# A change to a kernel

A Trainium2 kernel in raw Bass. Each change is traced through the code before it is run; then its result is given, and at the end why.

## The inputs

From the reference program:

~~~python
kernel_name = 'mk_flamingo_gated_d1_seqx_r4_4439c9'
~~~

The reference program's inputs, by name, type and shape:

~~~text
x: float32 [4, 512, 512]
ctx_2048: float32 [4, 512, 512]
g_xattn: float32 [1]
g_ffn: float32 [1]
L0_ffn_Wa: float32 [512, 1536]
L0_ffn_Wp: float32 [512, 512]
L0_ffn_w_std: float32 [16]
L0_ffn_w_rec: float32 [16]
~~~

## The kernel

This version passes the check below. Parts that the changes do not touch are left out, as marked.

~~~python
import concourse.bass as bass
from concourse import mybir
from concourse.alu_op_type import AluOpType as ALU
from contextlib import ExitStack
FP32 = mybir.dt.float32
FP32R = mybir.dt.float32r
BF16 = mybir.dt.bfloat16
U16 = mybir.dt.uint16
U32 = mybir.dt.uint32
ACT = mybir.ActivationFunctionType
AX = mybir.AxisListType
B, T, C = 4, 512, 512
H, D, R = 16, 32, 8
DS = D - R
P = 128
PV_ROWS = 64 + D + 1
NT = T // P
NK = C // P
# ... lines 19 to 22 left out
FP8_MAX, ACT_EPS, W_EPS, LN_EPS = 448.0, 1e-4, 1e-6, 1e-5
MAGIC, MIN_NORMAL, EXPONENT_BITS = 1.5 * 2.0 ** 20, 2.0 ** -6, 0x7F80
MAX_UNITS = [[(3, 0)], [(2, 0), (0, 384)], [(1, 0)]]
EXP_UNITS = [[(0, 0)], [(1, 0), (3, 384)], [(2, 0)]]
PROB_COL = [0, 512, 1024, 896]
# ... lines 28 to 41 stand in the diff
    ["Q3", "", "", ""],
    ["K3", "", "", "Y0"],
    ["Y1", "", "", ""],
    ["Y2", "", "", "Y3"],
    ["Y4", "", "", ""],
# ... lines 47 to 58 stand in the diff
    def __call__(self, ins, wait=lambda eng, sem, count: eng.wait_ge(sem, count)):
        self.n += 1
        ins.then_inc(self.sem, 1)
        wait(self.eng, self.sem, self.base + self.n)
    def at(self, base):
        self.base, self.n = base, 0
def flamingo_block(nc, x, ctx, g_xattn, g_ffn, wa, wp, w_std, w_rec, out):
    es = ExitStack()
    with es:
        def sb(name, shape, dt=FP32):
            return es.enter_context(nc.sbuf_tensor(name, shape, dt))
        def pb(name, dt=FP32):
            return es.enter_context(nc.psum_tensor(name, [P, 512], dt))
        def sem(name):
            return es.enter_context(nc.semaphore(name))
# ... lines 74 to 81 left out
        x_all = sb("x_all", [P, 2, NT, C])
        ctx_raw = sb("ctx_raw", [P, NT, C])
        tile_buf = sb("tile_buf", [P, 4, C])
# ... lines 85 to 88 left out
        values = sb("values", [P, T])
        def magic(n, k):
# ... lines 91 to 97 stand in the diff
        gates = sb("gates", [P, 2])
        wsr = sb("wsr", [P, 2, H])
        root_col = sb("root_col", [2 * H, 1])
        wsr_root = sb("wsr_root", [P, 2, H])
        neg_half = sb("neg_half", [P, NT])
# ... lines 103 to 107 left out
        tails = [x_all[:, 1, 1 + 2 * (i // 2), 256 * (i % 2):256 * (i % 2) + 2 * H * R]
                 .rearrange("p (q h e) -> p q h e", q=2, h=H) for i in range(NK)]
        late_raw = qk_hi[:].bitcast(FP32).rearrange("p g w t -> p (g w t)")[:, 0:NF]
# ... lines 111 to 123 stand in the diff
        max_bank = [pb("max_bank0"), pb("max_bank1")]
        exp_bank = [pb("exp_bank0"), pb("exp_bank1")]
        pv_bank = pb("pv_bank")
        turn_bank = pb("turn_bank")
# ... lines 128 to 138 left out
        s_wscaled = sem("s_wscaled")
        s_whi = sem("s_whi")
# ... lines 141 to 150 stand in the diff
        s_xscale = sem("s_xscale")
        s_scaled = sem("s_scaled")
# ... lines 153 to 158 stand in the diff
        s_cross, s_x1 = sem("s_cross"), sem("s_x1")
        s_qk, s_qkhi, s_qklo = sem("s_qk"), sem("s_qkhi"), sem("s_qklo")
# ... lines 161 to 177 left out
        def wait_apart(eng, sem, count):
            if not isinstance(count, int):
# ... lines 180 to 190 stand in the diff
        def first_bank(p):
            return (turn_bank, exp_bank[0])[p % 2]
        block = es.enter_context(nc.Block())
        @block.sync
        def _(sp):
# ... lines 196 to 198 left out
            def load_tiles(n, parity):
                for i in range(NT):
                    sp.dma_start(x_all[:, parity, i, :], x_v[n, i, :, :]).then_inc(s_xload[i], 16)
            def load_ctx(n):
                for i in range(NT):
# ... lines 204 to 208 left out
                    sp.dma_start(dst, src).then_inc(s_ctxload[i], 16)
            def stack(n, u, first=False):
# ... lines 211 to 213 left out
                for dst, w, parts in ((q_stack, 0, (qk_hi, qk_lo, qk_hi)), (k_stack, 1, (qk_hi, qk_hi, qk_lo))):
                    wait_apart(sp, s_qklo, 8 * n + 2 * g + w + 1)
                    for j in range(2):
                        rows = slice(D * (2 * (u % 2) + j), D * (2 * (u % 2) + j) + D)
                        for a, part in enumerate(parts):
                            sp.dma_start(dst[D * a:D * a + D, s, j, :].bitcast(FP32),
                                         part[rows, g % 2, w, :].bitcast(FP32)).then_inc(s_stack[s], 16)
# ... lines 221 to 223 left out
            for k in range(NK):
                sp.dma_start(raw_w[k], wa_v[:, k, :]).then_inc(s_wload[k], 16)
            sp.wait_ge(s_scaled, NT)
            load_ctx(1)
            sp.wait_ge(s_wvlo, NK)
            sp.dma_start(raw_wp, wp.rearrange("(k p) c -> p k c", p=P)).then_inc(s_wload[NK], 16)
            for u in range(SLOTS):
                stack(0, u, first=True)
            def body(b, more, ctx_more):
                if more:
                    for i in range(NT):
                        if isinstance(b, int):
                            dst, src = x_all[:, (b + 1) % 2, i, :], x_v[b + 1, i, :, :]
                        else:
                            dst = x_all[:, bass.ds((b + 1) % 2, 1), i, :]
                            src = x_v[bass.ds(b + 1, 1), i, :, :].rearrange("a p c -> p a c")
                        sp.dma_start(dst, src).then_inc(s_xload[i], 16)
# ... lines 241 to 247 stand in the diff
                        stack(b + 1, u)
                for done in () if late_output(b) else (B - 2, b) if isinstance(b, int) else (b,):
                    for i in range(NT):
                        wait_apart(sp, s_outt, FIRST_OUT + NT * done + i + 1)
                        if isinstance(done, int):
                            dst, src = out_v[done, i, :, :], x_all[:, done % 2, i, :]
                        else:
                            dst = out_v[bass.ds(done, 1), i, :, :].rearrange("a p c -> p a c")
                            src = x_all[:, bass.ds(done % 2, 1), i, :]
                        sp.dma_start(dst, src).then_inc(s_store, 16)
                if not late_output(b):
                    wait_apart(sp, s_store, 16 * NT * b + 16 * NT)
# ... lines 260 to 264 left out
        def _(pool):
            chain = Chain(pool, s_pool)
            pool.memset(neg_half[:], -0.5).then_inc(s_begun, 1)
# ... lines 268 to 276 left out
            pool.memset(k_stack[96:97, :, :, :].bitcast(FP32), 1.0).then_inc(s_const, 1)
            pool.wait_ge(s_const, 3)
# ... lines 279 to 295 stand in the diff
                return scales.unsqueeze(2).broadcast_to([P, NK, P])
            def scale_up(n, k):
                buf = tile_buf[:, k % 4, :]
# ... lines 299 to 304 stand in the diff
                    src, up = buf, x_up[:, k - NT, :]
                pool.tensor_tensor(blocks(buf), blocks(src), spread(up), ALU.mult).then_inc(s_scaled, 1)
            def quantise(n, k):
                buf = tile_buf[:, k % 4, :]
                pool.wait_ge(s_magic, 8 * n + k + 1)
                chain(pool.tensor_tensor(buf, buf, magic(n, k), ALU.add))
                pool.tensor_tensor(buf, buf, magic(n, k), ALU.subtract).then_inc(s_round, 1)
            def zero_future(b, u, j):
# ... lines 313 to 317 left out
                last = pool.affine_select(out=fourth, in_=fourth, compare_op=ALU.is_ge, fill=0.0,
                                          base=0, pattern=[[1, P]], channel_multiplier=-1)
                if j:
                    last.then_inc(s_causal, 1)
            def weight_lo(k):
# ... lines 323 to 325 left out
                hi = w_hi[:, k, :].bitcast(FP32)
# ... lines 327 to 330 left out
                pool.tensor_tensor(qk[:, :, DS:D], tail.rearrange("p q h e -> p (q h) e"),
                                   qk_h[:, :, DS:D], ALU.subtract).then_inc(s_wlo, 1)
            def weight_lo_v(k):
# ... lines 334 to 343 stand in the diff
                chain(pool.tensor_tensor(buf, buf, magic(0, NT + i), ALU.add))
                pool.tensor_tensor(buf, buf, magic(0, NT + i), ALU.subtract).then_inc(s_round, 1)
            inv_std1(0)
# ... lines 347 to 363 stand in the diff
            weight_lo(1)
            inv_std2(0, 0)
            weight_lo(2)
            inv_std2(0, 1)
# ... lines 368 to 400 stand in the diff
            def split_product(dst, l_hi, l_lo, r_hi, r_lo, done):
                for k in range(NK):
                    pe.matmul(dst, l_hi(k), r_hi(k), start=(k == 0), stop=False)
                    pe.matmul(dst, l_hi(k), r_lo(k), start=False, stop=False)
                    last = pe.matmul(dst, l_lo(k), r_hi(k), start=False, stop=(k == NK - 1))
                last.then_inc(done, 1)
            def turn(src, done, bank=turn_bank):
# ... lines 408 to 413 stand in the diff
                return lambda k: t[:, k, lo:lo + n]
            def side(kind, i, n, more, first=False):
                if kind in "WX":
                    k = i + (NT if kind == "X" else 0)
                    pe.wait_ge(s_quant, 8 * n + k + 1)
                    if k:
                        pe.wait_ge(s_tlo, 12 * n + k)
                    turn(tile_buf[:, k % 4, :], s_turn)
                elif kind == "H":
# ... lines 423 to 428 stand in the diff
                    elif not first:
                        pe.wait_ge(s_qklo, 8 * n - 1 + i)
                    pe.wait_ge(s_tlo, NT + 1 + i if first else 12 * n + NT + i + 1)
                    split_product(mm_bank[i % 2][:], rows_of(xt_hi, i), rows_of(xt_lo, i),
                                  cols_of(wt_hi, 0, C), cols_of(wt_lo, 0, C), s_cross)
                elif kind == "V":
                    if i < 2:
                        pe.wait_ge(s_qklo, 1 + i if first else 8 * n + 3 + i)
# ... lines 437 to 440 left out
                else:
                    w, g = (0 if kind in "qQ" else 1), i
                    if g == 0:
                        pe.wait_ge(s_x1, NT * n + 3 + w)
# ... lines 445 to 453 left out
                    at = C * w + P * g
                    split_product(mm_bank[w][:], cols_of(w_hi, at, P), cols_of(w_lo, at, P),
                                  cols_of(xt_hi, 0, T), cols_of(xt_lo, 0, T), s_qk)
            def scores_for_max(n, u, j, k, first=False):
# ... lines 458 to 463 left out
                for i, col in MAX_UNITS[k]:
                    width = P * (i + 1)
                    last = pe.matmul(bank[:, col:col + width], q_stack[0:96, s, j, P * i:P * i + P],
# ... lines 467 to 471 left out
            def scores_t(b, u, j, k):
# ... lines 473 to 478 left out
                for i, col in EXP_UNITS[k]:
                    last = pe.matmul(bank[:, col:col + T - P * i], k_stack[0:97, s, j, P * i:P * i + P],
                                     q_stack[0:97, s, j, P * i:T], start=True, stop=True)
                last.then_inc(s_st, 1)
            def weighted_values(b, u):
# ... lines 484 to 488 left out
                for m in range(NT):
                    for j in range(2):
                        last = pe.matmul(pv_bank[64 * j:64 * j + D + 1, P * m:T], v_aug[:, m, 2 * u + j, :],
# ... lines 492 to 494 left out
            def turn_values(b, u):
                pe.wait_ge(s_pvcopy, 8 * b + u + 1)
                for i in range(NT):
                    last = pe.transpose(pv_bank[:, P * i:P * i + PV_ROWS], values[0:PV_ROWS, P * i:P * i + P],
# ... lines 499 to 506 left out
            def out_half(b, half):
# ... lines 508 to 511 left out
                for k in (2, 3) if second else (0, 1):
# ... lines 513 to 515 left out
                    last = pe.matmul(bank, y_l, wp_hi[:, k, :], start=False, stop=(k == NK - 1))
                if second:
                    last.then_inc(s_wpmm, 1)
# ... lines 519 to 525 left out
            def late_half(half):
                b, i = B - 2, half // 2
                if half % 2 == 0 and i < 2:
                    pe.wait_ge(s_qklo, 8 * (B - 1) + 7 + i)
                elif half % 2 == 0:
                    pe.wait_ge(s_outt, FIRST_OUT + NT * b + i - 1)
# ... lines 532 to 537 stand in the diff
                if kind in "WX":
                    pe.wait_ge(s_quant, p + 1)
                else:
                    pe.wait_ge(s_hn, i + 1)
                if p >= 2:
                    pe.wait_ge(s_tlo, p - 1)
                turn(first_x[:, i, :] if kind == "X" else tile_buf[:, i, :], s_turn, first_bank(p))
                for k in {5: (0,), 6: (1,), 7: (2, 3)}.get(p, ()):
                    side("S", k, 0, True, first=True)
# ... lines 547 to 553 stand in the diff
            pe.wait_ge(s_const, 3)
# ... lines 555 to 560 left out
            side("V", 3, 0, True, first=True)
            for unit in (4, 5):
# ... lines 563 to 572 stand in the diff
                            side(kind, i, b if kind in "VQK" else b + 1, more)
                def max_pair(n, u, pair):
# ... lines 575 to 604 left out
                if more:
                    side("V", 0, n, more)
                weighted_values(b, STEPS - 1)
# ... lines 608 to 613 stand in the diff
                    max_pair(n, 0, 0)
                    side("V", 2, n, more)
                    max_pair(n, 0, 1)
# ... lines 617 to 626 stand in the diff
            act.dma_start(gates[:, 1:2], g_ffn.partition_broadcast(P)).then_inc(s_small, 16)
# ... lines 628 to 633 left out
            def turned_hi(k, n):
                act.wait_ge(s_turn, 12 * n + k + 1)
                dst = (wt_hi if k < NT else xt_hi)[:, :, P * (k % 4):P * (k % 4) + P]
                act.activation(dst, turn_bank[:].rearrange("p (k c) -> p k c", k=NK), ACT.Copy).then_inc(s_thi, 1)
            def scale_down(n, k):
                act.wait_ge(s_round, 8 * n + k + 1)
                for j in range(NK):
                    down = w_down[:, NK * k + j:NK * k + j + 1] if k < NT else x_down[:, k - NT, j:j + 1]
# ... lines 642 to 647 stand in the diff
                        act.wait_ge(s_stack[s], 192 * (2 * n + g // 2))
                act.wait_ge(s_qk, 8 * n + 2 * g + w + 1)
                act.activation(qk_hi[:, g % 2, w, :], mm_bank[w][:], ACT.Copy).then_inc(s_qkhi, 1)
            def side(kind, i, n):
                if kind in "WXH":
                    turned_hi("WXH".index(kind) * NT + i, n)
                elif kind == "V":
                    act.wait_ge(s_v, NT * n + i + 1)
                    act.activation(v_aug[:, i, :, 0:D], mm_bank[i % 2][:].rearrange("p (h d) -> p h d", h=H),
                                   ACT.Copy).then_inc(s_vcopy, 1)
                elif kind in "qkQK":
                    qk_split_hi(0 if kind in "qQ" else 1, i, n)
            def negate_max(n, u):
                s = u % SLOTS
                act.wait_ge(s_mt, 8 * n + u + 1)
                act.activation(neg_max[:], turned_max, ACT.Copy, scale=-1.0).then_inc(s_neg, 1)
# ... lines 664 to 673 left out
            def first_hi(p):
                kind, i = FIRST_TURNS[p]
                act.wait_ge(s_turn, p + 1)
                act.activation((wt_hi if kind == "W" else xt_hi)[:, :, P * i:P * i + P],
                               first_bank(p)[:].rearrange("p (k c) -> p k c", k=NK), ACT.Copy).then_inc(s_thi, 1)
            def first_down(p):
# ... lines 680 to 682 left out
                else:
                    act.wait_ge(s_round, i + 1 if kind == "W" else NT + i)
                for j in range(NK):
                    if kind == "W":
                        part, down = tile_buf[:, i, P * j:P * j + P], w_down[:, NK * i + j:NK * i + j + 1]
                    else:
                        part, down = first_x[:, i, P * j:P * j + P], x_down[:, i, j:j + 1]
                    last = act.activation(part, part, ACT.Copy, scale=down)
                last.then_inc(s_quant, 1)
            def weight_hi(k):
                act.wait_ge(s_wscaled, k + 1)
                raw = raw_w[k]
                act.activation(w_hi[:, k, 0:2 * C].rearrange("p (h e) -> p h e", e=D)[:, :, 0:DS],
                               raw[:, 0:2 * H * DS].rearrange("p (h e) -> p h e", e=DS), ACT.Copy)
                act.activation(w_hi[:, k, 0:2 * C].rearrange("p (h e) -> p h e", e=D)[:, :, DS:D],
# ... lines 698 to 703 stand in the diff
                    first_hi(p - 1)
                if p >= NT:
# ... lines 706 to 711 stand in the diff
            qk_split_hi(0, 0, 0, first=True)
            qk_split_hi(1, 0, 0, first=True)
            act.wait_ge(s_wload[NK], 16)
            act.activation(wp_hi[:], raw_wp, ACT.Copy).then_inc(s_whi, 1)
            for i in range(3):
                side("V", i, 0)
# ... lines 718 to 727 stand in the diff
                        scale_down(b + 1, k)
                def exp_pair(u, pair):
                    for unit in (2 * pair, 2 * pair + 1):
                        exponentials(b, u, unit // 3, unit % 3)
                def y_hi(i):
                    act.wait_ge(s_yt, NT * b + i + 1)
# ... lines 734 to 741 stand in the diff
                    if u:
                        copy_values(b, u - 1)
                    exp_pair(u, 0)
                    evacuate(u, 1)
                    exp_pair(u, 1)
                    evacuate(u, 2)
                    exp_pair(u, 2)
                    evacuate(u, 3)
                copy_values(b, STEPS - 1)
                if more:
                    side("V", 0, b + 1)
                    side("V", 1, b + 1)
                for i in range(3):
                    y_hi(i)
                if more:
                    side("V", 2, b + 1)
                    side("V", 3, b + 1)
                y_hi(3)
            per_batch(act, body)
# ... lines 761 to 770 stand in the diff
                                         ctx_raw[:, i, :].rearrange("p (k c) -> p k c", k=NK),
                                         AX.X, ALU.max, apply_absolute_value=True)
                if i == NT - 1:
                    last.then_inc(s_amax, 1)
            def scales(amax, up, down, eps):
                chain(dve.tensor_scalar(down, amax, eps, None, ALU.max))
# ... lines 777 to 785 stand in the diff
                if i == NT - 1:
                    chain(last, wait_apart)
# ... lines 788 to 801 stand in the diff
                if first and i == 0:
                    chain(last)
                else:
                    last.then_inc(s_xscale, 1)
            def rounding(n, k):
                dve.wait_ge(s_scaled, 8 * n + k + 1)
                m = magic(n, k)
                chain(dve.tensor_scalar(m.bitcast(U16), tile_buf[:, k % 4, :].bitcast(U16)[:, 1::2],
                                        EXPONENT_BITS, None, ALU.bitwise_and))
                dve.tensor_scalar(m, m, MIN_NORMAL, MAGIC, ALU.max, ALU.mult).then_inc(s_magic, 1)
            def turned_lo(k, n):
                dve.wait_ge(s_thi, 12 * n + k + 1)
                hi, lo = (wt_hi, wt_lo) if k < NT else (xt_hi, xt_lo)
                cols = slice(P * (k % 4), P * (k % 4) + P)
                dve.tensor_tensor(lo[:, :, cols], turn_bank[:].rearrange("p (k c) -> p k c", k=NK),
                                  hi[:, :, cols].bitcast(FP32), ALU.subtract).then_inc(s_tlo, 1)
            def residual(n, i):
                dve.wait_ge(s_cross, NT * n + i + 1)
                chain(dve.scalar_tensor_tensor(x_tile(n, i), like_x(mm_bank[i % 2][:], n), gates[:, 0:1],
# ... lines 821 to 832 stand in the diff
                                  ALU.subtract).then_inc(s_qklo, 1)
# ... lines 834 to 840 left out
            def maxima(n, u, j, k):
                unit = 3 * j + k
                wait_apart(dve, s_sm, 48 * n + 6 * u + unit + 1)
                for i, col in MAX_UNITS[k]:
                    width = P * (i + 1)
                    last = dve.tensor_tensor_reduce(max_bank[unit % 2][:, col:col + width], max_bank[unit % 2][:, col:col + width],
                                                    causal[:, T - width:T], 1.0, -3.0e38, ALU.add, ALU.max,
                                                    row_max[:, u % 2, NT * j + i:NT * j + i + 1])
                last.then_inc(s_max, 1)
            def normalise(b, u):
# ... lines 851 to 854 left out
                dve.tensor_tensor(y[:, :, 2 * D * u:2 * D * u + 2 * D].rearrange("p i (j d) -> p j i d", j=2),
                                  pv[:, :, :, 0:D], rd.unsqueeze(3).broadcast_to([P, 2, NT, D]),
# ... lines 857 to 863 stand in the diff
                chain(dve.tensor_scalar(m.bitcast(U16), first_x[:, i, :].bitcast(U16)[:, 1::2],
                                        EXPONENT_BITS, None, ALU.bitwise_and))
                return dve.tensor_scalar(m, m, MIN_NORMAL, MAGIC, ALU.max, ALU.mult)
            def first_rounding(i):
                buf = first_x[:, i, :]
                blocks = buf.rearrange("p (k c) -> p k c", k=NK)
# ... lines 870 to 872 left out
                dve.tensor_tensor(buf, buf, magic(0, NT + i), ALU.subtract).then_inc(s_xround, 1)
            def first_lo(p):
                kind, i = FIRST_TURNS[p]
                dve.wait_ge(s_thi, p + 1)
                hi, lo = (wt_hi, wt_lo) if kind == "W" else (xt_hi, xt_lo)
                cols = slice(P * i, P * i + P)
                dve.tensor_tensor(lo[:, :, cols], first_bank(p)[:].rearrange("p (k c) -> p k c", k=NK),
                                  hi[:, :, cols].bitcast(FP32), ALU.subtract).then_inc(s_tlo, 1)
            def weight_chunk(k):
# ... lines 882 to 886 left out
                for q in range(2):
                    dve.tensor_tensor(std[:, q], std[:, q],
                                      wsr_root[:, 0, :].unsqueeze(2).broadcast_to([P, H, DS]), ALU.mult)
                    last = dve.tensor_tensor(low[:, q], low[:, q],
# ... lines 891 to 896 left out
            for i in range(NT):
# ... lines 898 to 922 stand in the diff
                                    ALU.is_gt))
            dve.wait_ge(s_spread, 1)
            chain(dve.tensor_copy(wsr_root[:].rearrange("p q h -> p (q h)"), exp_bank[1][:, 0:2 * H]))
            first_magic(3).then_inc(s_magic, 1)
# ... lines 927 to 934 left out
            residual(0, 1)
# ... lines 936 to 986 stand in the diff
                def output(b, i):
                    dve.wait_ge(s_wpmm, NT * b + i + 1)
# ... lines 989 to 996 stand in the diff
                for u in range(STEPS):
# ... lines 998 to 1014 left out
                def y_lo(i):
# ... lines 1016 to 1033 stand in the diff
    import concourse.bacc as bacc
    from concourse.bass_utils import run_bass_kernel_spmd
# ... lines 1036 to 1045 left out
~~~

## The check

Each version is built for the chip and then run in the instruction-level simulator with its race detector on. The run must end, and the outputs must be finite and agree with the reference within bounds. A version can fail by a data race, a semaphore race, a deadlock, NaN or inf, wrong values, a read of memory that it has not written, or a refusal by the build. The simulator fills memory that was never written with NaN and refuses most reads of bytes that still belong to an earlier tile. The race detector takes semaphore waits and drains, with what follows from them, as order. Queue order serves between TensorE's matmuls and transposes, except in the row-tile case below; on another engine it does not order a compute instruction's write after an earlier compute instruction's read, whatever the distance. It also counts as data races, when nothing orders them, two engines on one PSUM bank and 32-partition quadrant, reads included; two matmuls from different row tiles of one tiling mode into one bank and quadrant; and two Pool instructions in which different Q7 cores both read or both write the same 16 partitions, the cores being counted from each operand's start partition. A wait on an engine's compute instruction covers its earlier compute instructions. Most reads of SBUF or PSUM bytes last written under another tensor's name are refused, padding included.

## Change 1, to the kernel above

~~~diff
--- before.py
+++ after.py
@@ -28,14 +28,14 @@
 UNIT_COL = [0, 512, 1024]
 UNIT_LEN = [512, 512, 256]
 FILL = [
-    ["Q2", "", "", "K2"],
-    ["Q3", "W0", "", "W1"],
-    ["K3", "W2", "", "W3"],
-    ["X0", "X1", "S0", ""],
-    ["S1 X2", "X3", "", "S2"],
-    ["S3", "H0", "", "H1"],
-    ["H2", "H3", "", "q0"],
-    ["k0", "", "q1", "k1"],
+    ["Q2", "W0", "", "W1"],
+    ["K2", "W2", "", "W3"],
+    ["Q3", "", "", ""],
+    ["K3", "X0", "", "X1"],
+    ["S0", "X2", "S1", "X3"],
+    ["S2", "H0", "H1", "S3"],
+    ["", "H2", "H3", "A0"],
+    ["q0", "A1", "k0", "q1 k1"],
 ]
 LAST_FILL = [
     ["Q2", "", "", "K2"],
@@ -47,12 +47,15 @@
     ["Y5", "", "", "Y6"],
     ["", "", "", "Y7"],
 ]
-DOWN = {(1, 0): [0], (1, 2): [1], (2, 0): [2], (2, 2): [3],
-        (2, 3): [4], (3, 0): [5], (3, 2): [6], (4, 0): [7]}
-DVE_CHAIN, POOL_CHAIN = 43, 11
-def pieces(u, gap, more):
+DOWN = {(0, 0): [0], (0, 2): [1], (1, 0): [2], (1, 2): [3],
+        (3, 0): [4], (3, 2): [5], (4, 0): [6], (4, 2): [7]}
+LN1 = {(1, 0): [0], (1, 1): [1], (1, 3): [2], (2, 0): [3]}
+LN2 = {(5, 0): [0, 1], (6, 0): [2, 3]}
+DVE_CHAIN, POOL_CHAIN = 40, 14
+def pieces(u, gap, more, ctx_more):
     for name in (FILL if more else LAST_FILL)[u][gap].split():
-        yield name[0], int(name[1])
+        if name[0] != "A" or ctx_more:
+            yield name[0], int(name[1])
 class Chain:
     def __init__(self, eng, sem):
         self.eng, self.sem, self.base, self.n = eng, sem, 0, 0
@@ -91,7 +94,7 @@
             if isinstance(n, int) and n == 0:
                 place = (values if k < NT else x_all[:, 1, 2, :])[:, 256 * (k % 2):256 * (k % 2) + 256]
             else:
-                place = y[:, k % 2, 256:512]
+                place = ctx_raw[:, k % NT, 0:256]
             return place.bitcast(BF16)
         ident = sb("ident", [P, P])
         causal = sb("causal", [P, T], BF16)
@@ -111,13 +114,16 @@
         raw_w = [work[:, 0:NF], work[:, NF:2 * NF], work[:, 2 * NF:3 * NF], late_raw]
         raw_wp = y[:]
         first_x = qk_lo[:].bitcast(FP32).rearrange("p g w t -> p (g w) t")
-        w_amax, w_top = sb("w_amax", [P, NT * NK]), sb("w_top", [P, NT * NK])
+        w_amax = sb("w_amax", [P, NT * NK])
+        w_top = tile_buf[0:NT * NK, 3, P:P + 1]
+        w_top_row = tile_buf[0:NT * NK, 3, 0:P]
         w_up, w_down = sb("w_up", [P, NT * NK]), sb("w_down", [P, NT * NK])
         x_amax = sb("x_amax", [P, NT, NK])
         x_up, x_down = sb("x_up", [P, NT, NK]), sb("x_down", [P, NT, NK])
         bn1, mv1 = sb("bn1", [P, NT, 6]), sb("mv1", [P, NT, 2])
         bn2, mv2 = sb("bn2", [P, NT, 6]), sb("mv2", [P, NT, 2])
         rstd1, rstd2 = sb("rstd1", [P, NT]), sb("rstd2", [P, NT])
+        shift1, shift2 = sb("shift1", [P, NT]), sb("shift2", [P, NT])
         row_max = sb("row_max", [P, 2, 8])
         neg_max = sb("neg_max", [8, P], FP32R)
         rden = sb("rden", [P, 8])
@@ -141,10 +147,13 @@
         s_wlo = sem("s_wlo")
         s_wvlo = sem("s_wvlo")
         s_xround = sem("s_xround")
+        s_xup = sem("s_xup")
         s_xload = [sem(f"s_xload{i}") for i in range(NT)]
         s_ctxload = [sem(f"s_ctxload{i}") for i in range(NT)]
         s_amax = sem("s_amax")
+        s_amaxt = sem("s_amaxt")
         s_top = sem("s_top")
+        s_topt = sem("s_topt")
         s_wscale = sem("s_wscale")
         s_var1, s_rstd1 = sem("s_var1"), sem("s_rstd1")
         s_rstd2 = sem("s_rstd2")
@@ -153,6 +162,7 @@
         s_magic = sem("s_magic")
         s_round = sem("s_round")
         s_quant = sem("s_quant")
+        s_xn = sem("s_xn")
         s_hn = sem("s_hn")
         s_turn = sem("s_turn")
         s_thi, s_tlo = sem("s_thi"), sem("s_tlo")
@@ -180,11 +190,15 @@
                 count = eng.to_reg(count)
                 eng.wait_ge(s_begun, 1)
             eng.wait_ge(sem, count)
-        def per_batch(eng, body, peeled=1):
-            with eng.Fori(0, B - peeled) as b:
-                body(b, True)
-            for b in range(B - peeled, B):
-                body(b, b < B - 1)
+        def per_batch(eng, body):
+            with eng.Fori(0, B - 2) as b:
+                body(b, True, True)
+            body(B - 2, True, False)
+            body(B - 1, False, False)
+        def x_tile(n, i):
+            return x_all[:, n % 2, i, :] if isinstance(n, int) else x_all[:, bass.ds(n % 2, 1), i, :]
+        def like_x(ap, n):
+            return ap if isinstance(n, int) else ap.unsqueeze(1)
         def late_output(b):
             return isinstance(b, int) and b == B - 2
         FIRST_TURNS = [(name[0], int(name[1])) for name in "W0 X0 W1 W2 W3 X1 X2 X3 H0 H1 H2 H3".split()]
@@ -241,7 +255,7 @@
                 for u in range(SLOTS, STEPS):
                     stack(b, u)
                 if ctx_more:
-                    wait_apart(sp, s_scaled, 8 * b + 8 + NT)
+                    wait_apart(sp, s_round, 8 * b + 16)
                     load_ctx(b + 2)
                 if more:
                     for u in range(SLOTS):
@@ -279,17 +293,16 @@
             pool.memset(v_aug[:, :, :, D:D + 1], 1.0)
             pool.memset(half, 0.5)
             chain(pool.memset(ones, 1.0))
-            def top(n):
-                wait_apart(pool, s_amax, n + 1)
-                pool.partition_all_reduce(w_top[:], w_amax[:], P, bass.bass_isa.ReduceOp.max).then_inc(s_top, 1)
-            def inv_std(n, mv, rstd, lo, hi, var_sem, rstd_sem, count):
+            def inv_std(n, mv, rstd, shift, lo, hi, var_sem, rstd_sem, count):
                 wait_apart(pool, var_sem, count)
+                pool.tensor_scalar(shift[:, lo:hi], mv[:, lo:hi, 0], -1.0, None, ALU.mult)
                 chain(pool.tensor_scalar(rstd[:, lo:hi], mv[:, lo:hi, 1], LN_EPS, None, ALU.add))
-                pool.tensor_tensor(rstd[:, lo:hi], rstd[:, lo:hi], neg_half[:, lo:hi], ALU.pow).then_inc(rstd_sem, 1)
+                chain(pool.tensor_tensor(rstd[:, lo:hi], rstd[:, lo:hi], neg_half[:, lo:hi], ALU.pow))
+                pool.tensor_tensor(shift[:, lo:hi], shift[:, lo:hi], rstd[:, lo:hi], ALU.mult).then_inc(rstd_sem, 1)
             def inv_std1(n):
-                inv_std(n, mv1, rstd1, 0, NT, s_var1, s_rstd1, n + 1)
+                inv_std(n, mv1, rstd1, shift1, 0, NT, s_var1, s_rstd1, n + 1)
             def inv_std2(n, pair):
-                inv_std(n, mv2, rstd2, 2 * pair, 2 * pair + 2, s_x1, s_rstd2, NT * n + 2 * pair + 2)
+                inv_std(n, mv2, rstd2, shift2, 2 * pair, 2 * pair + 2, s_x1, s_rstd2, NT * n + 2 * pair + 2)
             def blocks(ap):
                 return ap.rearrange("p (k c) -> p k c", k=NK)
             def spread(scales):
@@ -299,6 +312,8 @@
                 if k < NT:
                     if k == 0:
                         pool.wait_ge(s_wscale, n + 1)
+                    if not (isinstance(n, int) and n == 0):
+                        pool.wait_ge(s_turn, 12 * n - 3 + k)
                     src, up = ctx_raw[:, k, :], w_up[:, NK * k:NK * k + NK]
                 else:
                     pool.wait_ge(s_xscale, NT * n + k - NT + 1)
@@ -334,10 +349,6 @@
                 v0 = 2 * H * DS
                 pool.tensor_tensor(w_lo[:, k, 2 * C:NF], raw_w[k][:, v0:v0 + C],
                                    w_hi[:, k, 2 * C:NF].bitcast(FP32), ALU.subtract).then_inc(s_wvlo, 1)
-            def first_scale_up(i):
-                pool.wait_ge(s_xscale, i)
-                buf = blocks(first_x[:, i, :])
-                pool.tensor_tensor(buf, buf, spread(x_up[:, i, :]), ALU.mult).then_inc(s_scaled, 1)
             def first_round(i):
                 buf = first_x[:, i, :]
                 pool.wait_ge(s_magic, NT + i)
@@ -347,17 +358,13 @@
             pool.wait_ge(s_small, 96)
             chain(pool.tensor_scalar(root_col[:], root_col[:], 1e-8, None, ALU.max))
             pool.tensor_tensor(root_col[:], root_col[:], half, ALU.pow).then_inc(s_root, 1)
-            top(0)
             scale_up(0, 0)
             scale_up(0, 1)
             for k in range(NT):
                 quantise(0, k)
                 if k + 2 < NT:
                     scale_up(0, k + 2)
-            first_scale_up(1)
-            first_scale_up(2)
             first_round(1)
-            first_scale_up(3)
             first_round(2)
             first_round(3)
             weight_lo(0)
@@ -368,33 +375,43 @@
             weight_lo(3)
             for k in (3, 0, 1, 2):
                 weight_lo_v(k)
+            pool.sem_inc(s_round, 1)
+            scale_up(1, 0)
+            scale_up(1, 1)
+            quantise(1, 0)
+            scale_up(1, 2)
+            quantise(1, 1)
+            scale_up(1, 3)
+            quantise(1, 2)
+            quantise(1, 3)
             pool.wait_ge(s_whi, NK + 1)
             pool.tensor_tensor(wp_lo[:], raw_wp, wp_hi[:].bitcast(FP32), ALU.subtract).then_inc(s_wvlo, 1)
-            pool.sem_inc(s_scaled, 1)
-            pool.sem_inc(s_round, 1)
             first = chain.n
-            def body(b, more):
+            def body(b, more, ctx_more):
                 n = b + 1
-                chain.at(first + POOL_CHAIN * b)
-                before = {0: [(top, []), (scale_up, [0]), (scale_up, [1])],
-                          1: [(inv_std1, []), (scale_up, [3]), (quantise, [2])],
-                          2: [(quantise, [4]), (scale_up, [5])],
-                          3: [(scale_up, [7]), (quantise, [6])],
-                          4: [(inv_std2, [0])],
-                          5: [(inv_std2, [1])]}
-                after = {0: [(quantise, [0]), (scale_up, [2]), (quantise, [1])],
-                         1: [(quantise, [3]), (scale_up, [4])],
-                         2: [(quantise, [5]), (scale_up, [6])],
-                         3: [(quantise, [7])]}
+                if more:
+                    chain.at(first + POOL_CHAIN * b)
+                mid = {2: [(scale_up, n, 5)],
+                       3: [(quantise, n, 5), (scale_up, n, 7)]}
+                after = {0: [(inv_std1, n)],
+                         1: [(scale_up, n, 4)],
+                         2: [(quantise, n, 4), (scale_up, n, 6)],
+                         3: [(quantise, n, 6), (quantise, n, 7)],
+                         4: [(inv_std2, n, 0)],
+                         5: [(inv_std2, n, 1)]}
+                if ctx_more:
+                    mid[7] = [(scale_up, n + 1, 0), (scale_up, n + 1, 1)]
+                    after[7] = [(quantise, n + 1, 0), (scale_up, n + 1, 2), (quantise, n + 1, 1),
+                                (scale_up, n + 1, 3), (quantise, n + 1, 2), (quantise, n + 1, 3)]
                 for u in range(STEPS):
-                    for f, a in before.get(u, []) if more else []:
-                        f(n, *a)
                     zero_future(b, u, 0)
+                    for f, *a in mid.get(u, []) if more else []:
+                        f(*a)
                     zero_future(b, u, 1)
-                    for f, a in after.get(u, []) if more else []:
-                        f(n, *a)
-                if more:
-                    assert chain.n == POOL_CHAIN, chain.n
+                    for f, *a in after.get(u, []) if more else []:
+                        f(*a)
+                if ctx_more:
+                    assert chain.n == POOL_CHAIN, ("POOL_CHAIN", chain.n)
             per_batch(pool, body)
         @block.tensor
         def _(pe):
@@ -408,6 +425,15 @@
                 for k in range(NK):
                     last = pe.transpose(bank[:, P * k:P * k + P], src[:, P * k:P * k + P], ident[:])
                 last.then_inc(done, 1)
+            def ctx_turn(i, n):
+                if i == 0:
+                    if not (isinstance(n, int) and n == 0):
+                        pe.wait_ge(s_tlo, 12 * n)
+                    wait_apart(pe, s_amax, n + 1)
+                    pe.transpose(turn_bank[0:NT * NK, 0:P], w_amax[:], ident[:]).then_inc(s_amaxt, 1)
+                else:
+                    wait_apart(pe, s_top, n + 1)
+                    pe.transpose(turn_bank[:, 0:NT * NK], w_top_row, ident[0:NT * NK, 0:NT * NK]).then_inc(s_topt, 1)
             def rows_of(t, i):
                 return lambda k: t[:, k, P * i:P * i + P]
             def cols_of(t, lo, n):
@@ -423,6 +449,8 @@
                     pe.wait_ge(s_hn, NT * n + i + 1)
                     pe.wait_ge(s_tlo, 12 * n + 8 + i)
                     turn(tile_buf[:, i % 4, :], s_turn)
+                elif kind == "A":
+                    ctx_turn(i, n + 1)
                 elif kind == "S":
                     if i >= 2:
                         pe.wait_ge(s_x1, NT * n + i - 1)
@@ -532,6 +560,8 @@
                 out_half(b, half)
             pe.wait_ge(s_cleared, 1)
             pe.wait_ge(s_const, 1)
+            ctx_turn(0, 0)
+            ctx_turn(1, 0)
             pe.wait_ge(s_diag, 1)
             pe.matmul(exp_bank[1][:, 0:2 * H], ones, root_diag, start=True, stop=True).then_inc(s_spread, 1)
             for p, (kind, i) in enumerate(FIRST_TURNS):
@@ -547,7 +577,9 @@
             pe.wait_ge(s_tlo, 12)
             pe.wait_ge(s_wlo, NK)
             side("q", 0, 0, True)
+            ctx_turn(0, 1)
             side("k", 0, 0, True)
+            ctx_turn(1, 1)
             pe.wait_ge(s_wvlo, NK)
             for i in range(3):
                 side("V", i, 0, True, first=True)
@@ -563,10 +595,9 @@
                 scores_for_max(0, 0, 1, unit - 3, first=True)
             pe.wait_ge(s_vcopy, NT)
             side("k", 1, 0, True)
-            pe.wait_ge(s_wvlo, NK + 1)
-            def body(b, more):
+            def body(b, more, ctx_more):
                 def fill(u, gap):
-                    for kind, i in pieces(u, gap, more):
+                    for kind, i in pieces(u, gap, more, ctx_more):
                         if kind == "Y":
                             late_half(i)
                         else:
@@ -608,6 +639,8 @@
                 if more:
                     side("V", 1, n, more)
                 turn_values(b, STEPS - 1)
+                if ctx_more:
+                    pe.wait_ge(s_wscale, n + 2)
                 for i in range(3):
                     turn_y(b, i)
                 if more:
@@ -617,10 +650,11 @@
                     side("V", 3, n, more)
                     max_pair(n, 0, 2)
                 turn_y(b, 3)
+                pe.wait_ge(s_wvlo, NK + 1)
                 if not late_output(b):
                     for i in range(NT):
                         out_product(b, i, more)
-            per_batch(pe, body, peeled=2)
+            per_batch(pe, body)
         @block.scalar
         def _(act):
             act.dma_start(gates[:, 0:1], g_xattn.partition_broadcast(P)).then_inc(s_small, 16)
@@ -642,6 +676,27 @@
                     part = tile_buf[:, k % 4, P * j:P * j + P]
                     last = act.activation(part, part, ACT.Copy, scale=down)
                 last.then_inc(s_quant, 1)
+            def layernorm(n, i, rstd, shift, first=False):
+                buf = first_x[:, i, :] if first else tile_buf[:, i, :]
+                return act.activation(like_x(buf, n), x_tile(n, i), ACT.Identity,
+                                      bias=shift[:, i:i + 1], scale=rstd[:, i:i + 1])
+            def layernorm_x(n, i, first=False):
+                if i == 0:
+                    act.wait_ge(s_rstd1, n + 1)
+                if not first:
+                    wait_apart(act, s_turn, 12 * n + i + 1)
+                layernorm(n, i, rstd1, shift1, first).then_inc(s_xn, 1)
+            def layernorm_x1(n, i):
+                if i % 2 == 0:
+                    act.wait_ge(s_rstd2, 2 * n + i // 2 + 1)
+                wait_apart(act, s_turn, 12 * n + NT + i + 1)
+                layernorm(n, i, rstd2, shift2).then_inc(s_hn, 1)
+            def first_scale_up(i):
+                act.wait_ge(s_xscale, i)
+                for j in range(NK):
+                    part = first_x[:, i, P * j:P * j + P]
+                    last = act.activation(part, part, ACT.Copy, scale=x_up[:, i, j:j + 1])
+                last.then_inc(s_xup, 1)
             def qk_split_hi(w, g, n, first=False):
                 if not first and w == 0:
                     for s in (2 * g % SLOTS, 2 * g % SLOTS + 1):
@@ -698,6 +753,10 @@
                                tails[k].rearrange("p q h e -> p (q h) e"), ACT.Copy)
                 act.activation(w_hi[:, k, 2 * C:NF], raw[:, 2 * H * DS:2 * H * DS + C],
                                ACT.Copy).then_inc(s_whi, 1)
+            for i in range(NT):
+                layernorm_x(0, i, first=True)
+            for i in range(1, NT):
+                first_scale_up(i)
             for p in range(2 * NT):
                 first_down(p)
                 if 1 <= p <= NT:
@@ -706,6 +765,10 @@
                     first_hi(p)
             for k in range(NK):
                 weight_hi(k)
+            layernorm_x1(0, 0)
+            layernorm_x1(0, 1)
+            layernorm_x1(0, 2)
+            layernorm_x1(0, 3)
             for p in range(2 * NT, 3 * NT):
                 first_hi(p)
             act.wait_ge(s_wvlo, 1)
@@ -718,10 +781,10 @@
             qk_split_hi(0, 1, 0, first=True)
             side("V", 3, 0)
             qk_split_hi(1, 1, 0, first=True)
-            def body(b, more):
+            def body(b, more, ctx_more):
                 def fill(u, gap):
-                    for kind, i in pieces(u, gap, more):
-                        if kind != "Y":
+                    for kind, i in pieces(u, gap, more, ctx_more):
+                        if kind not in "YA":
                             side(kind, i, b if kind in "VQK" else b + 1)
                 def down(u, gap):
                     for k in DOWN.get((u, gap), []) if more else []:
@@ -734,8 +797,13 @@
                     act.activation(wt_hi[:, :, P * i:P * i + P], y_bank[i][:].rearrange("p (k c) -> p k c", k=NK),
                                    ACT.Copy).then_inc(s_yhi, 1)
                 def evacuate(u, gap):
+                    fill(u, gap)
+                    if more:
+                        for i in LN1.get((u, gap), []):
+                            layernorm_x(b + 1, i)
+                        for i in LN2.get((u, gap), []):
+                            layernorm_x1(b + 1, i)
                     down(u, gap)
-                    fill(u, gap)
                 for u in range(STEPS):
                     negate_max(b, u)
                     evacuate(u, 0)
@@ -761,10 +829,6 @@
         @block.vector
         def _(dve):
             chain = Chain(dve, s_dve)
-            def x_tile(n, i):
-                return x_all[:, n % 2, i, :] if isinstance(n, int) else x_all[:, bass.ds(n % 2, 1), i, :]
-            def like_x(ap, n):
-                return ap if isinstance(n, int) else ap.unsqueeze(1)
             def ctx_maximum(n, i):
                 dve.wait_ge(s_ctxload[i], 16 * n + 16)
                 last = dve.tensor_reduce(w_amax[:, NK * i:NK * i + NK],
@@ -777,9 +841,13 @@
                 chain(dve.reciprocal(up, down))
                 dve.tensor_scalar(up, up, FP8_MAX, None, ALU.mult)
                 return dve.tensor_scalar(down, down, 1.0 / FP8_MAX, None, ALU.mult)
+            def ctx_top(n):
+                dve.wait_ge(s_amaxt, n + 1)
+                chain(dve.tensor_reduce(w_top, turn_bank[0:NT * NK, 0:P], AX.X, ALU.max))
+                dve.tensor_copy(w_top_row, w_top.broadcast_to([NT * NK, P])).then_inc(s_top, 1)
             def ctx_scales(n):
-                dve.wait_ge(s_top, n + 1)
-                scales(w_top[:], w_up[:], w_down[:], W_EPS).then_inc(s_wscale, 1)
+                dve.wait_ge(s_topt, n + 1)
+                scales(turn_bank[:, 0:NT * NK], w_up[:], w_down[:], W_EPS).then_inc(s_wscale, 1)
             def x_stat(n, i):
                 wait_apart(dve, s_xload[i], 16 * n + 16)
                 last = dve.bn_stats(bn1[:, i, :], x_tile(n, i))
@@ -788,14 +856,9 @@
                     for t in range(NT):
                         last = dve.bn_aggr(mv1[:, t, :], bn1[:, t, :])
                     last.then_inc(s_var1, 1)
-            def layernorm_x(n, i, first=False):
-                if i == 0:
-                    dve.wait_ge(s_rstd1, n + 1)
-                if not first:
-                    dve.wait_ge(s_turn, 12 * n + i + 1)
+            def x_scales(n, i, first=False):
                 buf = first_x[:, i, :] if first else tile_buf[:, i, :]
-                chain(dve.tensor_scalar(like_x(buf, n), x_tile(n, i), mv1[:, i, 0:1], rstd1[:, i:i + 1],
-                                        ALU.subtract, ALU.mult))
+                dve.wait_ge(s_xn, NT * n + i + 1)
                 chain(dve.tensor_reduce(x_amax[:, i, :], buf.rearrange("p (k c) -> p k c", k=NK),
                                         AX.X, ALU.max, apply_absolute_value=True))
                 last = scales(x_amax[:, i, :], x_up[:, i, :], x_down[:, i, :], ACT_EPS)
@@ -821,12 +884,6 @@
                                                x_tile(n, i), ALU.mult, ALU.add), wait_apart)
                 chain(dve.bn_stats(bn2[:, i, :], x_tile(n, i)), wait_apart)
                 dve.bn_aggr(mv2[:, i, :], bn2[:, i, :]).then_inc(s_x1, 1)
-            def layernorm_x1(n, i):
-                if i % 2 == 0:
-                    dve.wait_ge(s_rstd2, 2 * n + i // 2 + 1)
-                dve.wait_ge(s_turn, 12 * n + NT + i + 1)
-                dve.tensor_scalar(like_x(tile_buf[:, i, :], n), x_tile(n, i), mv2[:, i, 0:1],
-                                  rstd2[:, i:i + 1], ALU.subtract, ALU.mult).then_inc(s_hn, 1)
             def qk_split_lo(w, g, n):
                 dve.wait_ge(s_qkhi, 8 * n + 2 * g + w + 1)
                 dve.tensor_tensor(qk_lo[:, g % 2, w, :], mm_bank[w][:], qk_hi[:, g % 2, w, :].bitcast(FP32),
@@ -857,7 +914,7 @@
                                   ALU.mult).then_inc(s_norm, 1)
             def first_magic(i):
                 if i:
-                    dve.wait_ge(s_scaled, NT + i)
+                    dve.wait_ge(s_xup, i)
                 if i == 3:
                     dve.wait_ge(s_round, NT + 1)
                 m = magic(0, NT + i)
@@ -898,25 +955,26 @@
                 x_stat(0, i)
             for i in range(NT):
                 ctx_maximum(0, i)
+            ctx_top(0)
+            x_scales(0, 0, first=True)
             ctx_scales(0)
-            layernorm_x(0, 0, first=True)
-            rounding(0, 0)
-            rounding(0, 1)
             dve.wait_ge(s_root, 1)
             dve.wait_ge(s_const, 1)
             dve.tensor_scalar(root_diag, ident[0:2 * H, 0:2 * H], root_col[:, 0:1], None,
                               ALU.mult).then_inc(s_diag, 1)
+            x_scales(0, 1, first=True)
+            x_scales(0, 2, first=True)
+            x_scales(0, 3, first=True)
+            rounding(0, 0)
+            rounding(0, 1)
             first_rounding(0)
-            layernorm_x(0, 1, first=True)
             rounding(0, 2)
             rounding(0, 3)
             first_lo(0)
             first_lo(1)
-            layernorm_x(0, 2, first=True)
             first_lo(2)
             first_magic(1).then_inc(s_magic, 1)
             first_lo(3)
-            layernorm_x(0, 3, first=True)
             first_magic(2).then_inc(s_magic, 1)
             first_lo(4)
             chain(dve.tensor_scalar(swap, wsr[:, 1, :].unsqueeze(2).broadcast_to([P, H, R]), 0.1, None,
@@ -936,51 +994,57 @@
             weight_chunk(3)
             residual(0, 2)
             residual(0, 3)
-            layernorm_x1(0, 0)
-            layernorm_x1(0, 1)
-            layernorm_x1(0, 2)
-            layernorm_x1(0, 3)
+            for i in range(NT):
+                ctx_maximum(1, i)
             first_lo(8)
             first_lo(9)
             first_lo(10)
             first_lo(11)
+            dve.sem_inc(s_magic, 1)
+            dve.sem_inc(s_xscale, 1)
             qk_split_lo(0, 0, 0)
+            ctx_top(1)
             qk_split_lo(1, 0, 0)
+            ctx_scales(1)
+            rounding(1, 0)
+            rounding(1, 1)
             dve.wait_ge(s_const, 2)
             maxima(0, 0, 0, 0)
+            rounding(1, 2)
             maxima(0, 0, 0, 1)
             qk_split_lo(0, 1, 0)
+            rounding(1, 3)
             maxima(0, 0, 0, 2)
             maxima(0, 0, 1, 0)
             maxima(0, 0, 1, 1)
             maxima(0, 0, 1, 2)
             qk_split_lo(1, 1, 0)
-            dve.sem_inc(s_magic, 1)
-            dve.sem_inc(s_xscale, 1)
             first = chain.n
             dve.sem_inc(s_outt, FIRST_OUT)
-            own = {(0, -1): [(ctx_maximum, [0]), (ctx_maximum, [1]), (ctx_maximum, [2]), (ctx_maximum, [3])],
-                   (0, 0): [(ctx_scales, [])],
-                   (0, 1): [(x_stat, [0]), (x_stat, [1])],
-                   (0, 2): [(rounding, [0]), (x_stat, [2])],
-                   (0, 3): [(x_stat, [3]), (rounding, [1])],
-                   (1, 0): [(rounding, [2])],
-                   (1, 1): [(rounding, [3])],
-                   (1, 2): [(layernorm_x, [0])],
-                   (2, -1): [(layernorm_x, [1])],
-                   (2, 0): [(rounding, [4])],
-                   (2, 2): [(rounding, [5]), (layernorm_x, [2])],
-                   (2, 3): [(layernorm_x, [3])],
-                   (3, 0): [(rounding, [6])],
-                   (3, 1): [(rounding, [7])],
-                   (5, -1): [(layernorm_x1, [0]), (layernorm_x1, [1])],
-                   (5, 1): [(layernorm_x1, [2]), (layernorm_x1, [3])]}
-            def body(b, more):
+            own = {(0, 2): [(x_stat, 0), (x_stat, 1)],
+                   (0, 3): [(x_stat, 2), (x_stat, 3)],
+                   (1, 1): [(x_scales, 0)],
+                   (1, 3): [(x_scales, 1)],
+                   (2, 0): [(x_scales, 2)],
+                   (2, 1): [(x_scales, 3)],
+                   (2, 2): [(rounding, 4)],
+                   (2, 3): [(rounding, 5)],
+                   (3, 1): [(rounding, 6)],
+                   (3, 3): [(rounding, 7)]}
+            own_ctx = {(5, 0): [(ctx_maximum, 0)],
+                       (5, 1): [(ctx_maximum, 1)],
+                       (5, 3): [(ctx_maximum, 2)],
+                       (6, 0): [(ctx_maximum, 3)],
+                       (7, 3): [(rounding, 0)]}
+            def body(b, more, ctx_more):
                 n = b + 1
-                chain.at(first + DVE_CHAIN * b)
+                if more:
+                    chain.at(first + DVE_CHAIN * b)
                 def fill(u, gap):
-                    for kind, i in pieces(u, gap, more):
-                        if kind != "Y":
+                    for kind, i in pieces(u, gap, more, ctx_more):
+                        if kind == "A":
+                            (ctx_scales if i else ctx_top)(n + 1)
+                        elif kind != "Y":
                             side(kind, i, b if kind in "VQK" else n)
                         elif i % 2:
                             output(B - 2, i // 2)
@@ -989,8 +1053,10 @@
                     dve.scalar_tensor_tensor(x_tile(b, i), like_x(mm_bank[i % 2][:], b), gates[:, 1:2],
                                              x_tile(b, i), ALU.mult, ALU.add).then_inc(s_outt, 1)
                 def beside(u, gap):
-                    for f, a in own.get((u, gap), []) if more else []:
-                        f(n, *a)
+                    for f, k in own.get((u, gap), []) if more else []:
+                        f(n, k)
+                    for f, k in own_ctx.get((u, gap), []) if ctx_more else []:
+                        f(n + 1, k)
                 def max_pair(n, u, pair):
                     for unit in (2 * pair, 2 * pair + 1):
                         maxima(n, u, unit // 3, unit % 3)
@@ -1016,18 +1082,22 @@
                     dve.wait_ge(s_yhi, NT * b + i + 1)
                     dve.tensor_tensor(wt_lo[:, :, P * i:P * i + P], y_bank[i][:].rearrange("p (k c) -> p k c", k=NK),
                                       wt_hi[:, :, P * i:P * i + P].bitcast(FP32), ALU.subtract).then_inc(s_ylo, 1)
+                if ctx_more:
+                    rounding(n + 1, 1)
                 for i in range(3):
                     y_lo(i)
                 if more:
                     for pair in range(3):
                         max_pair(n, 0, pair)
+                        if ctx_more and pair < 2:
+                            rounding(n + 1, 2 + pair)
                 y_lo(3)
                 if not late_output(b):
                     for i in range(NT):
                         output(b, i)
-                if more:
-                    assert chain.n == DVE_CHAIN, chain.n
-            per_batch(dve, body, peeled=2)
+                if ctx_more:
+                    assert chain.n == DVE_CHAIN, ("DVE_CHAIN", chain.n)
+            per_batch(dve, body)
 _INS = ["x", "ctx_2048", "g_xattn", "g_ffn", "L0_ffn_Wa", "L0_ffn_Wp", "L0_ffn_w_std", "L0_ffn_w_rec"]
 def kernel(**inputs):
     import numpy as np
~~~

### Trace

1. Hunks in order.
 - FILL, DOWN, LN1, LN2, chain constants and `pieces`: a new schedule, with "A" pieces gated by `ctx_more`.
 - `magic`: for n≥1 its place moves from `y` to `ctx_raw[:, k % NT, 0:256]`.
 - `w_top` and `w_top_row` become views of `tile_buf` slot 3; `shift1`, `shift2` are new.
 - New semaphores `s_xup`, `s_amaxt`, `s_topt`, `s_xn`.
 - `per_batch`: loop over B-2 batches, then two peeled; `x_tile`, `like_x` hoisted.
 - SP: the wait for `load_ctx(b + 2)` becomes `s_round, 8 * b + 16`.
 - Pool: `top` and `first_scale_up` go; `inv_std` adds shift; `scale_up` gains an `s_turn` wait; batch 1's first four `scale_up`/`quantise` move into the prologue; the `sem_inc` lines change; the body is rescheduled.
 - PE: `ctx_turn` through `turn_bank`; an `s_wscale` wait before `turn_y`; the `s_wvlo` wait moves.
 - ACT: takes over both layernorms and `first_scale_up`.
 - DVE: `ctx_top`, `x_scales`, new prologue order, new `own` tables.

2. Context maximum, n=0. PE `ctx_turn(0, 0)` waits `s_amax` 1, then transposes `w_amax` [128,16] to `turn_bank[0:16, 0:128]`. DVE `ctx_top` waits `s_amaxt` 1, reduces into `w_top`, chains, and copies to `w_top_row` with `s_top`. PE transposes [16,128] to [128,16] using `ident[0:16, 0:16]`. DVE scales from `turn_bank[:, 0:16]`, one PSUM input. Shapes agree, and the operands sit in legal memories. The first overwrite of slot 3 is Pool's `scale_up(0, 3)`, behind `pool.wait_ge(s_wscale, n + 1)`, which follows PE's read.

3. Same for n=1. `ctx_turn(0, 1)` waits `s_tlo` 12 and `s_amax` 2. `ctx_top(1)` follows `first_lo(11)` on DVE, which waits `s_thi` 12; that value follows PE's turn of H3 out of slot 3. So slot 3 and `turn_bank` are free.

4. Does ACT's layernorm overwrite live tiles? `layernorm_x(0, i, first=True)` writes `first_x`; DVE reads it behind `s_xn`, and `first_scale_up(i)` waits `s_xscale` i. `layernorm_x1(0, i)` waits `s_turn` 5 to 8, and W3 is turn p=4, so at 5 all four W tiles in `tile_buf` are turned. Its `bias=shift`, `scale=rstd` gives rstd·x − mean·rstd. `shift` is written by Pool before `rstd_sem` is raised, and the last multiply follows the chained wait that covers the first one. Nothing wrong here.

5. Magic in `ctx_raw`: `load_ctx(1)` fills it after `s_scaled` 4. `rounding(1, k)` overwrites columns 0:256 of tile k only behind `s_scaled` 8+k+1, after `scale_up(1, k)` read tile k. The refill for b=0 waits `s_round` 16. Round count: quantise(0,0..3) gives 4, `first_round` 3, `sem_inc` 1, so 8; batch 1 adds 8, so 16. Consistent.

6. The counts of the other batch-wide semaphores need the same check after moving work off Pool.
 - `s_magic`: rounding(0,0..3) 4, `first_magic` 1..3 gives 3, `dve.sem_inc` 1: 8. Good.
 - `s_xscale`: x_scales 1..3 gives 3, `sem_inc` 1: 4. Good.
 - `s_scaled`: before, `scale_up(0, 0..3)` gave 4, `first_scale_up(1..3)` 3, and `pool.sem_inc(s_scaled, 1)` 1, making 8. After, `first_scale_up` sits on ACT and raises `s_xup`, and the diff removes `pool.sem_inc(s_scaled, 1)` with no replacement; only `pool.sem_inc(s_round, 1)` comes back. Batch 0 therefore leaves 4.

7. Who waits with base 8? `rounding` is untouched: `dve.wait_ge(s_scaled, 8 * n + k + 1)`. For `rounding(1, 0)` in the DVE prologue that is 9. Could unprinted lines raise `s_scaled`? The old `first_magic(i)` waited `s_scaled, NT + i` for the i-th of Pool's `first_scale_up`, and the printed old increments already summed to exactly the 8 that base 8n needs. An extra 4 from unseen, unchanged lines would have put the old count at 12 before batch 1. The printed sum stands.

8. Follow Pool. After `weight_lo_v` and the `s_round` increment: `scale_up(1, 0)` waits `s_wscale` 2 and `s_turn` 9, and raises `s_scaled` to 5. `scale_up(1, 1)` raises it to 6. Then `quantise(1, 0)` does `pool.wait_ge(s_magic, 8 * n + k + 1)`, which is 9. `s_magic` is 8 by then.

9. Follow DVE. It passes `ctx_scales(1)`, which gives Pool its `s_wscale` 2, and reaches `rounding(1, 0)`: wait for `s_scaled` 9. The ninth `s_magic` comes only from that rounding's last instruction. Pool holds at `s_magic` 9 with `s_scaled` at 6; DVE holds at `s_scaled` 9. Even if Pool ran on, `scale_up(1, 2)` and `(1, 3)` would reach only 8. `s_scaled` is raised nowhere else in printed code; SP only waits on it, at NT. The cycle is closed on every schedule.

10. Is something met earlier in the prologue? `first_magic(i)` now waits `s_xup` i, raised by ACT after `s_xscale` i, which DVE raises earlier in its own queue: no cycle. `inv_std2` waits `s_x1`, from residuals on DVE ahead of the stop. SP's `load_ctx(1)` needs `s_scaled` 4, which is reached, so `ctx_maximum(1, i)` gets its data. The moved `s_wvlo` NK+1 wait on PE now stands after `turn_y(b, 3)`, before every printed early `out_product`; where `late_half` runs it has passed too, in the loop batches.

11. Remaining body places, briefly. A0 at (6,3) waits `s_tlo` 12(b+2), met by H3 at (6,2); `s_amax` b+3 is met by `ctx_maximum` 3 at (6,0). Whether `turned_max` shares `turn_bank` is in lines left out. The body is never reached by DVE or Pool in any case.

12. Forecast: the prologue up to `ctx_scales(1)` traces clean, then DVE at `s_scaled` 9 and Pool at `s_magic` 9 should wait on each other for ever, since four counts of `s_scaled` were lost with `first_scale_up` and the removed `sem_inc`. This is certain on every schedule and outranks any possible body race.

Verdict before the run: it deadlocks (chance of passing: 3 in 100).

### Result

The version deadlocked.

~~~text
DeadlockException: Deadlock detected!
simulate(): machine quiescent with 56 timeline(s) still parked — deadlock:
  core 0 I-100: parked on SemWait { wait: SyncWait { sync_type: semaphore, id: 149, ant_name: Some("s_qklo"), wait_mode: sem_ge_imm, wait_value: Some(3), wait_reg: None }, receive_overhead_ns: 0 }
  core 0 I-1406: parked on SemWait { wait: SyncWait { sync_type: semaphore, id: 161, ant_name: Some("s_max"), wait_mode: sem_ge_imm, wait_value: Some(1), wait_reg: None }, receive_overhead_ns: 29 }
~~~

## Trying a fix

Steps 6 to 9 found this fault. I-1406 awaits `s_max` 1, and DVE stands at `rounding(1, 0)`, before the first `maxima`. I-100 awaits `s_qklo` 3, the `qk_split_lo(0, 1, 0)` further down that queue. Pool must supply the four missing `s_scaled` counts before `scale_up(1, 0)`.

~~~diff
--- before.py
+++ after.py
@@ -376,4 +376,5 @@
             for k in (3, 0, 1, 2):
                 weight_lo_v(k)
+            pool.sem_inc(s_scaled, NT)
             pool.sem_inc(s_round, 1)
             scale_up(1, 0)
~~~

Batch 0 then leaves `s_scaled` at 8, so `scale_up(1, 0)` makes the 9 that `rounding(1, 0)` awaits. The new increment follows `quantise(0, 3)`, whose `s_magic` wait follows the fourth count, so the waits of batch 0 and SP's wait for `NT` do not race with it. The printed chain totals, 14 and 40, agree. The remaining risk is a body race that the deadlock hid, likely around `turn_bank`, whose other users are partly left out. Chance of passing: 84 in 100.

The patched version passed the check.

The run confirms that four added counts of `s_scaled` end the deadlock; the patched version was not run on a chip. The patch cures the fault and gives up no overlap or part of the change. The forecast's "The printed chain totals, 14 and 40, agree" needs, for 14, that the left-out lines of `zero_future` chain nothing, and, for 40, one chained instruction per `normalise`, partly left out. The passed asserts on `POOL_CHAIN` and `DVE_CHAIN` bear both out.

## Why change 1 failed

The rule comes from the code: `rounding` waits `dve.wait_ge(s_scaled, 8 * n + k + 1)`, so batch 0 must leave `s_scaled` at 8. Before the change, Pool's three `first_scale_up` calls and `pool.sem_inc(s_scaled, 1)` supplied the half that `scale_up(0, k)` does not.

A chip would hang too: the Trainium skill's page on debugging hangs lists an unsatisfiable set of semaphore waits as a cause.

The trace in hindsight. Steps 6 to 9 decided it, and they hold on a recount. Step 7 argued around unprinted lines from the old sum 4 + 3 + 1 = 8, and the repair's `NT` bears it out. Step 11 left open whether `turned_max` shares `turn_bank`; the patched version keeps those body lines and passed in the simulator.

To carry over. When work moves to another engine and raises a new semaphore, recount the old semaphore's total per batch against every wait with a fixed base such as `8 * n`, including any dropped `sem_inc` that padded the first batch.
